# A change to a kernel

A Trainium2 kernel in Tile for eight cores. Each change is traced through the code before it is run; then its result is given, and at the end why.

## The inputs

From the reference program:

~~~python
kernel_name = 'mk_conv_seq_d2_conv_nchw512_3912d8'
~~~

The reference program's inputs, by name, type and shape, before any split over the cores:

~~~text
x: bfloat16 [8, 512, 32, 32]
L0_conv_Wq: bfloat16 [512, 512]
L0_conv_bq: bfloat16 [512]
L0_conv_Wk: bfloat16 [512, 512]
L0_conv_bk: bfloat16 [512]
L0_conv_Wv: bfloat16 [512, 512]
L0_conv_bv: bfloat16 [512]
L0_conv_Wo: bfloat16 [512, 512]
L0_conv_bo: bfloat16 [512]
L0_conv_Wsp: bfloat16 [8, 512]
L0_conv_bsp: bfloat16 [8]
L0_conv_Wse1: bfloat16 [32, 512]
L0_conv_bse1: bfloat16 [32]
L0_conv_Wse2: bfloat16 [512, 32]
L0_conv_bse2: bfloat16 [512]
L0_conv_gamma: bfloat16 [512]
L0_conv_beta: bfloat16 [512]
L1_conv_PE: bfloat16 [32, 32, 32]
L1_conv_Wq: bfloat16 [256, 512]
L1_conv_bq: bfloat16 [256]
L1_conv_Wk: bfloat16 [256, 512]
L1_conv_bk: bfloat16 [256]
L1_conv_Wv: bfloat16 [512, 512]
L1_conv_bv: bfloat16 [512]
L1_conv_W1: bfloat16 [512, 512]
L1_conv_b1: bfloat16 [512]
L1_conv_W2: bfloat16 [512, 512]
L1_conv_b2: bfloat16 [512]
~~~

## The kernel

This version passes the check below.

~~~python
import math
from contextlib import ExitStack
import ml_dtypes
import numpy as np
from concourse import bass, mybir
from concourse.libnrt import PhysicalAddress, get_dma_mask_from_physical, logical_to_physical_core_id
BF = mybir.dt.bfloat16
F32 = mybir.dt.float32
AF = mybir.ActivationFunctionType
OP = mybir.AluOpType
AX = mybir.AxisListType
NT = 8
CT = 4
H = 8
def input_shard_spec():
    return {"x": (("core_a", "core_b", "hbm"), None, None, None)}
def _pool_tables():
    n = np.arange(1024)
    r, c = n // 32, n % 32
    pm = np.zeros((1024, 49), np.float32)
    up = np.zeros((49, 1024), np.float32)
    for i in range(7):
        r0, r1 = math.floor(i * 32 / 7), math.ceil((i + 1) * 32 / 7)
        for j in range(7):
            c0, c1 = math.floor(j * 32 / 7), math.ceil((j + 1) * 32 / 7)
            pm[(r >= r0) & (r < r1) & (c >= c0) & (c < c1), i * 7 + j] = 1.0
    cell = (r * 7 // 32) * 7 + (c * 7 // 32)
    up[cell, n] = 1.0
    return pm, up
SCALE0 = 0.125
SCALE1 = 1.0 / math.sqrt(32.0)
def send_piece(tc, cc, sem, dst_ap, src_ap, first, stores):
    for arm in tc.SwitchCoreId([mybir.EngineType.Pool, mybir.EngineType.SP], n=256):
        rank = arm.logical % 8
        if rank == 0:
            if first:
                cc.wait_entry_barrier(synchronizes=dst_ap(None))
            inc = 0
            for r in range(1, 8):
                src = logical_to_physical_core_id(arm.logical + r, arm.node_id_4, trn_type="TRN2")
                inc += bin(get_dma_mask_from_physical(src, arm.pa.phys)).count("1")
            cc.wait_inc(sem, inc, acquire=dst_ap(None))
            stores()
        else:
            dst = logical_to_physical_core_id(arm.logical - rank, arm.node_id_4, trn_type="TRN2")
            pa = PhysicalAddress.from_phys(dst, node_id=arm.node_id_4)
            cc.remote_dma(dst_ap(rank), src_ap, remote_sem=sem, pid=pa.pnc, routing_id=pa.rid,
                          dma_engine_mask=get_dma_mask_from_physical(arm.pa.phys, dst))
def kernel(tc, ins, outs):
    nc = tc.nc
    out = outs[0]
    pm_np, up_np = _pool_tables()
    pm_d = nc.inline_tensor(np.ascontiguousarray(pm_np.reshape(8, 128, 49).transpose(1, 0, 2)), name="pm_tab")
    up_d = nc.inline_tensor(up_np.astype(ml_dtypes.bfloat16), name="up_tab")
    id_d = nc.inline_tensor(np.eye(128).astype(ml_dtypes.bfloat16), name="id_tab")
    hm_np = np.zeros((128, 2), np.float32)
    for i in range(2):
        hm_np[(np.arange(128) % 64) // 32 == i, i] = 1.0
    hmask_d = nc.inline_tensor(hm_np, name="hmask_tab")
    def mm(*a, **k):
        return tc.keep_in_program_order(nc.tensor.matmul(*a, **k))
    def pin(inst, on=True):
        return tc.keep_in_program_order(inst) if on else inst
    def trn(*a):
        return tc.keep_in_program_order(nc.tensor.transpose(*a))
    with ExitStack() as es:
        cp = es.enter_context(tc.sbuf_pool(name="const", bufs=1))
        ep = es.enter_context(tc.sbuf_pool(name="epool", bufs=14))
        sp = es.enter_context(tc.sbuf_pool(name="small", bufs=2))
        ps_av = es.enter_context(tc.psum_pool(name="ps_av", bufs=1))
        ps0 = ExitStack()
        ps_s = ps0.enter_context(tc.psum_pool(name="ps_s0", bufs=2))
        ps_pj = ps0.enter_context(tc.psum_pool(name="ps_pj", bufs=2))
        def slot(dt=F32):
            return ps_s.tile([128, 2, 512] if dt == F32 else [128, 4, 512], dt, tag="s", name="s")
        bsrc = ["pj"]
        flip = [0]
        def bank(dt=F32):
            shape = [128, 1, 512] if dt == F32 else [128, 2, 512]
            if bsrc[0] == "pj":
                return ps_pj.tile(shape, dt, tag="pj", name="pj")
            if bsrc[0] == "av":
                flip[0] ^= 1
                return ps_av.tile(shape, dt, tag=f"av{flip[0]}", name="pj")
            return slot(dt)
        def accs():
            return [ps_av.tile([128, 512], F32, tag=f"av{j}", name=f"av{j}") for j in range(2)]
        xs = cp.tile([128, CT, 1024], BF, name="xs", tag="tx")
        xin = ins["x"].rearrange("b (t p) h w -> p (b t) (h w)", p=128)
        for t in range(CT):
            (nc.sync if t % 2 == 0 else nc.scalar).dma_start(out=xs[:, t, :], in_=xin[:, t, :])
        wse1 = cp.tile([32, 512], BF, name="wse1")
        nc.sync.dma_start(out=wse1[:], in_=ins["L0_conv_Wse1"][:, :])
        ident = cp.tile([128, 128], BF, name="ident")
        nc.scalar.dma_start(out=ident[:], in_=id_d[:, :])
        wse2 = cp.tile([128, CT, 32], BF, name="wse2")
        nc.scalar.dma_start(out=wse2[:], in_=ins["L0_conv_Wse2"].rearrange("(t p) j -> p t j", p=128))
        wT = {}
        for nm in ["L0_conv_Wq", "L0_conv_Wk", "L0_conv_Wv", "L0_conv_Wo", "L1_conv_Wq", "L1_conv_Wk",
                   "L1_conv_Wv", "L1_conv_W1", "L1_conv_W2"]:
            ro = ins[nm].shape[0]
            w = cp.tile([128, CT, ro], BF, name="wT_" + nm, tag="tw_" + nm)
            nc.sync.dma_start_transpose(out=w[:, :, :], in_=ins[nm][:, :])
            wT[nm] = w
        col = {}
        vcols = {}
        def load_vecs(tag, vecs):
            n = sum(k for _, k in vecs)
            vrow = cp.tile([n, 128], BF, name="vrow" + tag)
            o = 0
            for name, k in vecs:
                if k == 2:
                    for c in range(2):
                        for d in range(2):
                            nc.gpsimd.dma_start(out=vrow[o:o + 2, d * 64 + c * 32:d * 64 + c * 32 + 32],
                                                in_=ins[name].rearrange("(k c d e) -> c d k e", k=2, c=2, d=2)[c, d])
                else:
                    nc.gpsimd.dma_start(out=vrow[o:o + k, :], in_=ins[name].rearrange("(k p) -> k p", p=128))
                col[name] = (tag, o)
                o += k
            return vrow
        def turn_vecs(tag, vrow):
            n = vrow.shape[0]
            p = bank(BF)
            trn(p[:, 0, 0:n], vrow[:, :], ident[0:n, 0:n])
            vcols[tag] = cp.tile([128, n], F32, name="vcol" + tag)
            nc.vector.tensor_copy(vcols[tag][:], p[:, 0, 0:n])
        def vc(name, t, k=1):
            tag, o = col[name]
            return vcols[tag][:, o + t:o + t + k]
        def vcd(name, t):
            tag, o = col[name]
            return vcols[tag][:, bass.ds(t + o, 1)]
        vrow_a = load_vecs("a", [("L0_conv_bse2", 4), ("L0_conv_bq", 4), ("L0_conv_bk", 4)])
        bse1 = cp.tile([32, 1], BF, name="bse1")
        nc.gpsimd.dma_start(out=bse1[:], in_=ins["L0_conv_bse1"].rearrange("(p f) -> p f", f=1))
        wsp = cp.tile([8, 512], BF, name="wsp")
        nc.gpsimd.dma_start(out=wsp[:], in_=ins["L0_conv_Wsp"][:, :])
        rows = cp.tile([1, 512 * 2 + 8], BF, name="rows")
        nc.gpsimd.dma_start(out=rows[:, 1024:1032], in_=ins["L0_conv_bsp"].rearrange("(o f) -> o f", o=1))
        pm = cp.tile([128, NT, 49], F32, name="pm", tag="toT")
        nc.gpsimd.dma_start(out=pm[:], in_=pm_d[:, :, :])
        up = cp.tile([49, 1024], BF, name="up")
        nc.gpsimd.dma_start(out=up[:], in_=up_d[:, :])
        vrow_b = load_vecs("b", [("L0_conv_bv", 4), ("L0_conv_gamma", 4), ("L0_conv_beta", 4), ("L1_conv_b1", 4),
                                 ("L1_conv_b2", 4), ("L1_conv_bq", 2), ("L1_conv_bk", 2)])
        for i, nm in enumerate(["L0_conv_bo", "L1_conv_bv"]):
            nc.gpsimd.dma_start(out=rows[:, 512 * i:512 * (i + 1)], in_=ins[nm].rearrange("(o f) -> o f", o=1))
        hmask = cp.tile([128, 2], F32, name="hmask")
        nc.gpsimd.dma_start(out=hmask[:], in_=hmask_d[:, :])
        k1 = cp.tile([128, 2, 1024], BF, name="k1")
        def load_pe():
            for t in range(2):
                for j in range(4):
                    nc.gpsimd.dma_start(out=k1[32 * j:32 * j + 32, t, :], in_=ins["L1_conv_PE"].rearrange("d h w -> d (h w)"))
        load_pe()
        ones = cp.tile([1, 128], BF, name="ones")
        nc.vector.memset(ones[:], 1.0)
        onesc = cp.tile([128, 1], F32, name="onesc")
        nc.vector.memset(onesc[:], 1.0)
        e8 = cp.tile([1, 128], BF, name="e8")
        nc.vector.memset(e8[:], 0.0)
        nc.vector.memset(e8[:, 8:9], 1.0)
        xpow = cp.tile([128, 1], F32, name="xpow")
        nc.vector.memset(xpow[:], -0.5)
        mrow = cp.tile([128, 1024], BF, name="mrow")
        mv = cp.tile([128, CT, 128], BF, name="mv")
        psum_x = cp.tile([128, CT], F32, name="psum_x")
        xf = cp.tile([128, CT, 1024], BF, name="xf", tag="txf")
        for t in range(CT):
            nc.vector.tensor_scalar(xf[:, t, :], xs[:, t, :], 1.0, 0.0, OP.mult, OP.add, accum_out=psum_x[:, t:t + 1])
        w_ps = slot(BF)
        for t in range(CT):
            trn(w_ps[:, 0, t * 32:(t + 1) * 32], wse1[:, t * 128:(t + 1) * 128], ident[0:32, 0:32])
        for t in range(CT):
            trn(w_ps[0:32, 2, t * 128:(t + 1) * 128], wse2[:, t, :], ident[:, :])
        wse1T = cp.tile([128, CT, 32], BF, name="wse1T")
        nc.scalar.copy(wse1T[:], w_ps[:, 0, 0:128].rearrange("p (t k) -> p t k", t=CT))
        wse2T = cp.tile([32, 512], BF, name="wse2T")
        nc.scalar.copy(wse2T[:], w_ps[0:32, 2, :])
        turn_vecs("a", vrow_a)
        w3_ps = slot(BF)
        for t in range(CT):
            trn(w3_ps[:, 0, t * 8:t * 8 + 8], wsp[:, t * 128:(t + 1) * 128], ident[0:8, 0:8])
        wspT = cp.tile([128, CT, 8], BF, name="wspT")
        nc.scalar.copy(wspT[:], w3_ps[:, 0, 0:32].rearrange("p (t k) -> p t k", t=CT))
        pooled = cp.tile([128, CT], BF, name="pooled")
        nc.vector.tensor_scalar(pooled[:], psum_x[:], 1.0 / 1024, None, OP.mult)
        h_ps = slot()
        for t in range(CT):
            mm(h_ps[0:32, 0, 0:1], wse1T[:, t, :], pooled[:, t:t + 1], start=t == 0, stop=t == CT - 1)
        h1 = cp.tile([32, 1], BF, name="h1")
        nc.vector.tensor_scalar(h1[:], h_ps[0:32, 0, 0:1], bse1[:], 0.0, OP.add, OP.max)
        for t in range(CT):
            mm(h_ps[:, 1, t:t + 1], wse2T[:, t * 128:(t + 1) * 128], h1[:], start=True, stop=True)
        cw = cp.tile([128, CT], F32, name="cw")
        nc.vector.tensor_tensor(cw[:], h_ps[:, 1, 0:CT], vc("L0_conv_bse2", 0, 4), OP.add)
        nc.scalar.activation(cw[:], cw[:], AF.Tanh, scale=0.5)
        nc.vector.tensor_scalar(cw[:], cw[:], 0.5, 0.5, OP.mult, OP.add)
        for t in (0, 3, 1, 2):
            if t == 3:
                nc.scalar.activation(xf[:, t, :], xs[:, t, :], AF.Copy, scale=cw[:, t:t + 1])
            else:
                nc.vector.tensor_scalar(xf[:, t, :], xs[:, t, :], cw[:, t:t + 1], None, OP.mult)
        sp_ps = slot()
        for n in range(NT):
            for t in range(CT):
                mm(sp_ps[:, 0, n * 8:n * 8 + 8], xs[:, t, n * 128:(n + 1) * 128], wspT[:, t, :],
                   start=(n == 0 and t == 0), stop=False, skip_group_check=True)
        for n in range(NT):
            mm(sp_ps[:, 0, n * 8:n * 8 + 8], ones[:, 0:128], rows[:, 1024:1032], start=False, stop=True, skip_group_check=True)
        th = cp.tile([128, 64], F32, name="th")
        nc.scalar.activation(th[:], sp_ps[:, 0, 0:64], AF.Tanh, scale=0.5)
        mgb = cp.tile([49, 8], BF, name="mgb")
        mtok = cp.tile([128, NT, H], F32, name="mtok")
        minv = cp.tile([128, NT, H], F32, name="minv")
        def mask_cells():
            p = bank()
            for n in range(NT):
                mm(p[0:49, 0, 0:8], pm[:, n, :], th[:, n * 8:n * 8 + 8], start=n == 0, stop=n == NT - 1)
            nc.vector.tensor_scalar(mgb[:], p[0:49, 0, 0:8], 0.0, None, OP.is_gt)
        def mask_tokens():
            p = bank()
            for n in range(NT):
                mm(p[:, 0, n * 8:n * 8 + 8], up[:, n * 128:(n + 1) * 128], mgb[:], start=True, stop=True)
            nc.vector.tensor_copy(mtok[:], p[:, 0, 0:64].rearrange("p (n h) -> p n h", n=NT))
            nc.vector.tensor_copy(v0[:, :, :, 64:65], mtok[:].unsqueeze(3))
            nc.vector.tensor_scalar(minv[:], mtok[:], -1.0, 1.0, OP.mult, OP.add)
        def mask_rows():
            nc.vector.memset(mrow[:], 1.0)
            for c in range(2):
                p = bank()
                mm(p[0:8, 0, :], mgb[:], up[:, c * 512:(c + 1) * 512], start=True, stop=True)
                nc.vector.tensor_scalar(mrow[0:8, c * 512:(c + 1) * 512], p[0:8, 0, :], -1.0, 1.0, OP.mult, OP.add)
        qk0 = cp.tile([128, 2, CT, 1024], BF, name="qk0", tag="tqk0")
        q0, k0 = qk0[:, 0], qk0[:, 1]
        v01 = cp.tile([128, NT * H * 65 + NT * 512], BF, name="v01", tag="tv01")
        v0 = v01[:, 0:NT * H * 65].rearrange("p (m h d) -> p m h d", m=NT, h=H)
        v1 = v01[:, NT * H * 65:].rearrange("p (m c) -> p m c", m=NT)
        est = cp.tile([128, 16, 2, 512], BF, name="est", tag="tbig")
        X1 = cp.tile([128, CT, 1024], BF, name="X1")
        qz = cp.tile([128, 2, 2, 1024], BF, name="qz")
        oT = cp.tile([128, CT, 1024], BF, name="oT", tag="toT")
        u9 = cp.tile([128, 512], BF, name="u9")
        bvb = cp.tile([128, 512], BF, name="bvb")
        wqk1 = {}
        dens = cp.tile([128, 128], F32, name="dens")
        denall = dens[:, 0:64].rearrange("p (a t j n) -> p a t j n", a=2, t=CT, j=2)
        tot0 = dens[:, 64:96].rearrange("p (h m j) -> p h m j", h=CT, m=4)
        sum1 = dens[:, 96:128].rearrange("p (h m j) -> p h m j", h=CT, m=4)
        sum0 = cp.tile([128, CT, 4, 2, 2], F32, name="sum0")
        def hsl(a):
            return slice(a * 512, (a + 1) * 512)
        def proj0(p, b, dst, w, bn, t, c, act=False):
            for ct in range(CT):
                mm(p[:, b, :], wT[w][:, ct, t * 128:(t + 1) * 128], xf[:, ct, hsl(c)], start=ct == 0, stop=ct == CT - 1)
            yield
            if act:
                nc.scalar.activation(dst[:, t, hsl(c)], p[:, b, :], AF.Identity, bias=vc(bn, t))
            else:
                nc.vector.tensor_scalar(dst[:, t, hsl(c)], p[:, b, :], vc(bn, t), None, OP.add)
        def q_0(p, b, t, c, act=False):
            return proj0(p, b, q0, "L0_conv_Wq", "L0_conv_bq", t, c, act)
        def k_0(p, b, t, c, act=False):
            return proj0(p, b, k0, "L0_conv_Wk", "L0_conv_bk", t, c, act)
        def v_0(p, b, m):
            for ct in range(CT):
                mm(p[:, b, :], xf[:, ct, m * 128:(m + 1) * 128], wT["L0_conv_Wv"][:, ct, :], start=ct == 0, stop=ct == CT - 1)
            yield
            mb = mtok[:, m, :].unsqueeze(2).to_broadcast([128, H, 64])
            nc.vector.tensor_tensor(v0[:, m, :, 0:64], p[:, b, :].rearrange("p (h d) -> p h d", h=H), mb, OP.mult)
            vdone.add(m)
        vdone = set()
        def mean_rows(p, b):
            xmean = cp.tile([128, CT], BF, name="xmean")
            nc.vector.tensor_tensor(xmean[:], pooled[:], cw[:], OP.mult)
            for t in range(CT):
                for ct in range(CT):
                    mm(p[:, b, t:t + 1], wT["L0_conv_Wv"][:, ct, t * 128:(t + 1) * 128], xmean[:, ct:ct + 1],
                       start=ct == 0, stop=ct == CT - 1)
            yield
            nc.vector.memset(mv[:], 0.0)
            for t in range(CT):
                for j in range(2):
                    nc.vector.tensor_copy(mv[64 * j:64 * j + 64, t, 2 * t + j:2 * t + j + 1], p[64 * j:64 * j + 64, b, t:t + 1])
                nc.vector.tensor_copy(mv[:, t, 8:9], vc("L0_conv_bv", t))
        def u_rows(p, b):
            for ct in range(CT):
                mm(p[:, b, :], mv[:, ct, :], wT["L0_conv_Wo"][:, ct, :], start=ct == 0, stop=False)
            mm(p[:, b, :], e8[:], rows[:, 0:512], start=False, stop=True)
            yield
            nc.vector.tensor_copy(u9[:], p[:, b, :])
        def bv_rows(p, b):
            mm(p[:, b, :], ones[:, 0:128], rows[:, 512:1024], start=True, stop=True)
            yield
            nc.vector.tensor_copy(bvb[:], p[:, b, :])
        def prep_l1():
            for nm in ("L1_conv_Wq", "L1_conv_Wk"):
                w = cp.tile([128, CT, 256], BF, name="wp_" + nm)
                src = wT[nm][:].rearrange("p t (k c d e) -> p t k c d e", k=2, c=2, d=2)
                dst = w[:].rearrange("p t (k d c e) -> p t k d c e", k=2, c=2, d=2)
                for t in range(CT):
                    for k in range(2):
                        for c in range(2):
                            nc.gpsimd.tensor_copy(dst[:, t, k, :, c, :], src[:, t, k, c, :, :])
                wqk1[nm] = w
            start_qk()
        def start_qk():
            for t in range(2):
                for i in range(2):
                    nc.vector.tensor_scalar(qz[:, t, i, :], k1[:, t, :], vc("L1_conv_bq", t), hmask[:, i:i + 1], OP.add, OP.mult)
                nc.vector.tensor_scalar(k1[:, t, :], k1[:, t, :], vc("L1_conv_bk", t), None, OP.add)
        at = {}
        atT = {}
        yn = {}
        def half_tiles(a):
            at[a] = cp.tile([128, 4, 512], BF, name=f"at{a}", tag="tat")
            atT[a] = cp.tile([128, CT, 512], BF, name=f"atT{a}", tag=f"tatT{a}")
            yn[a] = cp.tile([128, 4, 512], BF, name=f"yn{a}", tag="tyn")
        def s_0(u):
            a, t, m = u
            s = slot()
            ms = slice(m * 128, (m + 1) * 128)
            for j in range(2):
                mm(s[:, j, :], k0[64 * j:64 * j + 64, t, ms], q0[64 * j:64 * j + 64, t, hsl(a)], start=True, stop=True)
            e = ep.tile([128, 2, 512], BF, tag="e", name="e")
            nc.scalar.activation(e[:], s[:], AF.Exp, scale=SCALE0)
            return e
        def av_0(a, t, m, e, av):
            for n in range(4):
                for j in range(2):
                    mm(av[j][:, n * 65:n * 65 + 65], e[:, j, n * 128:(n + 1) * 128], v0[:, m, 2 * t + j, :],
                       start=(m == 0 and n == 0), stop=m == NT - 1, skip_group_check=True)
        def fin_0(a, t, av):
            den = denall[:, a, t]
            mi = minv[:, 4 * a:4 * a + 4, 2 * t:2 * t + 2].rearrange("p n h -> p h n")
            mk = mtok[:, 4 * a:4 * a + 4, 2 * t:2 * t + 2].rearrange("p n h -> p h n")
            avv = [av[j][:, 0:260].rearrange("p (n d) -> p n d", n=4) for j in range(2)]
            r = sp.tile([128, 2, 4], F32, tag="r", name="r")
            for j in range(2):
                nc.vector.tensor_tensor(den[:, j], avv[j][:, :, 64], mi[:, j], OP.add)
            nc.vector.reciprocal(r[:], den)
            nc.vector.tensor_tensor(r[:], r[:], mk, OP.mult)
            for j in range(2):
                h = 2 * t + j
                nc.vector.tensor_tensor(at[a][:, :, h * 64:(h + 1) * 64], avv[j][:, :, 0:64],
                                        r[:, j].unsqueeze(2).to_broadcast([128, 4, 64]), OP.mult)
        def tr_at(p, b, a, t):
            for n in range(4):
                trn(p[:, b, n * 128:(n + 1) * 128], at[a][:, n, t * 128:(t + 1) * 128], ident[:])
            yield
            pin(nc.vector.tensor_copy(atT[a][:, t, :], p[:, b, :]), a == 1)
        def wo_ln(p, b, a, n):
            ns = slice((4 * a + n) * 128, (4 * a + n + 1) * 128)
            y = p[:, b, :]
            mm(y, mrow[:, ns], u9[:], start=True, stop=False, skip_group_check=True)
            for ct in range(CT):
                mm(y[:, ct * 128:(ct + 1) * 128], xf[:, ct, ns], ident[:], start=False, stop=False, skip_group_check=True)
            for ct in range(CT):
                mm(y, atT[a][:, ct, n * 128:(n + 1) * 128], wT["L0_conv_Wo"][:, ct, :], start=False, stop=ct == CT - 1, skip_group_check=True)
            yield
            yield from norm(y, yn[a][:, n, :], a == 1)
        def norm(y, dst, on=False):
            st = sp.tile([128, 6], F32, tag="st", name="st")
            pin(nc.vector.bn_stats(st[:], y), on)
            mvv = sp.tile([128, 2], F32, tag="mvv", name="mvv")
            pin(nc.vector.bn_aggr(mvv[:], st[:]), on)
            rs = sp.tile([128, 1], F32, tag="rs", name="rs")
            pin(nc.vector.tensor_scalar(rs[:], mvv[:, 1:2], 1e-5, None, OP.add), on)
            nc.gpsimd.tensor_tensor(rs[:], rs[:], xpow[:], OP.pow)
            yield
            pin(nc.vector.tensor_scalar(dst, y, mvv[:, 0:1], rs[:], OP.subtract, OP.mult), on)
        def tr_x1(p, b, a, ct):
            for n in range(4):
                trn(p[:, b, n * 128:(n + 1) * 128], yn[a][:, n, ct * 128:(ct + 1) * 128], ident[:])
            yield
            pin(nc.vector.tensor_scalar(X1[:, ct, hsl(a)], p[:, b, :], vc("L0_conv_gamma", ct), vc("L0_conv_beta", ct), OP.mult, OP.add), a == 1)
        def proj1(p, b, nm, t, c):
            for ct in range(CT):
                mm(p[:, b, :], wqk1[nm][:, ct, t * 128:(t + 1) * 128], X1[:, ct, hsl(c)], start=ct == 0, stop=ct == CT - 1)
        def q_1(p, b, t, c):
            proj1(p, b, "L1_conv_Wq", t, c)
            yield
            for i in range(2):
                qd = qz[:, t, i, hsl(c)]
                nc.vector.scalar_tensor_tensor(qd, p[:, b, :], hmask[:, i:i + 1], qd, OP.mult, OP.add)
        def k_1(p, b, t, c):
            proj1(p, b, "L1_conv_Wk", t, c)
            yield
            nc.vector.tensor_tensor(k1[:, t, hsl(c)], p[:, b, :], k1[:, t, hsl(c)], OP.add)
        def v_1(p, b, m):
            for ct in range(CT):
                mm(p[:, b, :], X1[:, ct, m * 128:(m + 1) * 128], wT["L1_conv_Wv"][:, ct, :], start=ct == 0, stop=ct == CT - 1)
            yield
            pin(nc.vector.tensor_tensor(v1[:, m, :], p[:, b, :], bvb[:], OP.add), m < 4)
        def s_1pair(hp, m, c, e):
            t, i = divmod(hp, 2)
            s = slot()
            ms = slice(m * 128, (m + 1) * 128)
            for j in range(2):
                mm(s[:, j, :], k1[64 * j:64 * j + 64, t, ms], qz[64 * j:64 * j + 64, t, i, hsl(c)], start=True, stop=True)
            nc.scalar.activation(e, s[:], AF.Exp, scale=SCALE1)
        def sums(hp, m, e, part):
            for j in range(2):
                jk = sp.tile([128, 512], BF, tag="jk", name="jk")
                nc.vector.tensor_scalar(jk[:], e[:, j, :], 1.0, 0.0, OP.mult, OP.add, accum_out=sum0[:, hp, m, j, part:part + 1])
        def s_1full(hp, m):
            t, i = divmod(hp, 2)
            ms = slice(m * 128, (m + 1) * 128)
            s = [slot(), slot()]
            for c in range(2):
                for j in range(2):
                    mm(s[j][:, c, :], k1[64 * j:64 * j + 64, t, ms], qz[64 * j:64 * j + 64, t, i, hsl(c)], start=True, stop=True)
            es_ = []
            for j in range(2):
                e = ep.tile([128, 2, 512], BF, tag="e", name="e")
                nc.scalar.activation(e[:], s[j][:], AF.Exp, scale=SCALE1, accum_out=sum1[:, hp, m - 4, j:j + 1])
                es_.append(e)
            return es_
        vn = {}
        def vscale0(hp):
            sm = sp.tile([128, 4, 2], F32, tag="sm", name="sm")
            nc.vector.tensor_tensor(tot0[:, hp], sum0[:, hp, :, :, 0], sum0[:, hp, :, :, 1], OP.add)
            nc.vector.reciprocal(sm[:], tot0[:, hp])
            w = cp.tile([128, 8, 2, 64], BF, tag="tw_L1_conv_W" + "qk"[hp % 2], name="vn")
            nc.vector.tensor_tensor(w[:, 0:4], v1[:, 0:4, hp * 128:(hp + 1) * 128].rearrange("p m (h d) -> p m h d", h=2),
                                    sm[:].unsqueeze(3).to_broadcast([128, 4, 2, 64]), OP.mult)
            vn[hp] = w
        def vscale1(hp, m):
            sm = sp.tile([128, 2], F32, tag="sm1", name="sm1")
            nc.vector.reciprocal(sm[:], sum1[:, hp, m - 4, :])
            nc.vector.tensor_tensor(vn[hp][:, m], v1[:, m, hp * 128:(hp + 1) * 128].rearrange("p (h d) -> p h d", h=2),
                                    sm[:].unsqueeze(2).to_broadcast([128, 2, 64]), OP.mult)
        def av_1(hp, m, ea, eb, av):
            for c in range(2):
                for j, e in enumerate((ea[c], eb[c])):
                    mm(av[c][64 * j:64 * j + 64, :], vn[hp][:, m, j, :], e, start=m == 0, stop=m == NT - 1)
        def fin_1(hp, c, av, act):
            (nc.scalar.copy if act else nc.vector.tensor_copy)(oT[:, hp, hsl(c)], av[c][:])
        def chunk(*work, dt=F32):
            if bsrc[0] != "s" and (dt == F32 or len(work) > 2):
                per = 1 if dt == F32 else 2
                for i in range(0, len(work), per):
                    p = bank(dt)
                    parts = [f(p, b, *args) for b, (f, *args) in enumerate(work[i:i + per])]
                    for g in parts:
                        next(g)
                    for g in parts:
                        for _ in g:
                            pass
                return
            p = bank(dt)
            parts = [f(p, b, *args) for b, (f, *args) in enumerate(work)]
            for g in parts:
                next(g)
            for g in parts:
                for _ in g:
                    pass
        half_tiles(0)
        L0U = [(a, t, m) for a in range(2) for t in range(CT) for m in range(NT)]
        held = {}
        def begin(key, *w, dt=F32):
            def run():
                p = bank(dt)
                held[key] = [f(p, b, *args) for b, (f, *args) in enumerate(w)]
                for g in held[key]:
                    next(g)
            return run
        def step(*keys):
            def run():
                for k in keys:
                    for g in held[k]:
                        next(g, None)
            return run
        def work(*w, dt=F32):
            return lambda: chunk(*w, dt=dt)
        bg = {
            0: [work((v_0, 0), (v_0, 1))],
            1: [work((k_0, 1, 0), (k_0, 1, 1))],
            2: [work((q_0, 1, 0), (v_0, 2))],
            3: [work((v_0, 3), (v_0, 4))],
            4: [work((v_0, 5),)],
            5: [work((v_0, 6), (k_0, 2, 0))],
            6: [work((v_0, 7), (k_0, 2, 1))],
            7: [work((q_0, 2, 0),)],
            8: [work((k_0, 3, 0),), lambda: turn_vecs("b", vrow_b)],
            9: [work((k_0, 3, 1),), prep_l1],
            10: [work((q_0, 3, 0),)],
            12: [mask_rows, work((tr_at, 0, 0), (tr_at, 0, 1), dt=BF)],
            13: [work((q_0, 0, 1),)],
            14: [work((mean_rows,),), work((bv_rows,),)],
            15: [work((u_rows,),)],
            16: [lambda: half_tiles(1), work((q_0, 1, 1),)],
            17: [work((tr_at, 0, 2), (tr_at, 0, 3), dt=BF)],
            18: [work((wo_ln, 0, 0),)],
            19: [work((wo_ln, 0, 1),)],
            20: [work((wo_ln, 0, 2),)],
            21: [work((wo_ln, 0, 3),)],
            22: [work((q_0, 2, 1),)],
            23: [work(*[(tr_x1, 0, ct) for ct in range(CT)], dt=BF)],
            24: [work((k_1, 0, 0),)],
            25: [work((q_1, 0, 0),)],
            26: [work((q_0, 3, 1),)],
            27: [work((k_1, 1, 0),)],
            28: [work((q_1, 1, 0),)],
            29: [work((tr_at, 1, 0), (tr_at, 1, 1), dt=BF), work((v_1, 0),)],
            30: [work((tr_at, 1, 2), dt=BF), work((v_1, 1),)],
            32: [begin("v", (v_1, 2), (v_1, 3))],
            33: [work((tr_at, 1, 3), dt=BF), step("v")],
            34: [begin(0, (wo_ln, 1, 0)), begin(1, (wo_ln, 1, 1)), step(0, 1, 0)],
            35: [begin(2, (wo_ln, 1, 2)), step(1, 2)],
            36: [begin(3, (wo_ln, 1, 3)), step(2, 3, 3)],
            38: [work(*[(tr_x1, 1, ct) for ct in range(CT)], dt=BF)],
            39: [work((q_1, 0, 1),)],
            40: [work((k_1, 0, 1),), work((v_1, 4),)],
            41: [work((v_1, 5),)],
            42: [work((v_1, 6),), work((v_1, 7),)],
            43: [work((q_1, 1, 1),)],
            45: [work((k_1, 1, 1),)],
        }
        def pump(i):
            for f in bg.pop(i, ()):
                f()
        pend = []
        cur = {}
        def do_av0(limit, keep):
            n = 0
            while pend and n < limit and len(pend) > keep and pend[0][2] in vdone:
                a, t, m, e = pend.pop(0)
                if m == 0:
                    if n:
                        pump(ses)
                    cur["av"] = accs()
                av_0(a, t, m, e, cur["av"])
                if m == NT - 1:
                    fin_0(a, t, cur["av"])
                n += 1
        ses = 0
        chunk((q_0, 0, 0), (k_0, 0, 0, True))
        for s_i in range(32):
            for u in L0U[2 * s_i:2 * s_i + 2]:
                pend.append((*u, s_0(u)))
            if s_i == 0:
                mask_cells()
                chunk((k_0, 0, 1, True),)
                mask_tokens()
            do_av0(3, 2)
            pump(ses)
            ses += 1
        ps0.close()
        ps_s = es.enter_context(tc.psum_pool(name="ps_s1", bufs=3))
        bsrc[0] = "s"
        for s_i in range(8):
            for k in range(2):
                hp, m = divmod(2 * s_i + k, 4)
                s_1pair(hp, m, 0, est[:, hp * 4 + m])
            do_av0(2, 0)
            pump(ses)
            if s_i == 0:
                bsrc[0] = "av"
            if s_i >= 6:
                for m in (2 * s_i - 12, 2 * s_i - 11):
                    sums(0, m, est[:, m], 0)
            ses += 1
        assert not pend
        eb = {}
        def av_step(hp, m):
            a0, a1 = (est[:, hp * 4 + m], eb[hp, m]) if m < 4 else eb[hp, m]
            if m < 4:
                av_1(hp, m, (a0[:, 0, :], a1[:, 0, :]), (a0[:, 1, :], a1[:, 1, :]), cur["av"])
            else:
                av_1(hp, m, (a0[:, 0, :], a0[:, 1, :]), (a1[:, 0, :], a1[:, 1, :]), cur["av"])
        for hp in range(CT):
            for s_i in range(2):
                for m in (2 * s_i, 2 * s_i + 1):
                    e = ep.tile([128, 2, 512], BF, tag="e", name="e")
                    s_1pair(hp, m, 1, e[:])
                    eb[hp, m] = e
                    sums(hp, m, e, 1)
                if hp:
                    av_step(hp - 1, 4 + s_i)
                pump(ses)
                ses += 1
            vscale0(hp)
            for m in range(4, 8):
                eb[hp, m] = s_1full(hp, m)
                vscale1(hp, m)
                if hp and m < 6:
                    av_step(hp - 1, m + 2)
                if m == 5:
                    pump(ses)
                    bsrc[0] = "s"
                    if hp:
                        for c in range(2):
                            fin_1(hp - 1, c, cur["av"], False)
                    cur["av"] = accs()
                if hp < CT - 1:
                    sums(hp + 1, m - 4, est[:, hp * 4 + m], 0)
                for mm_ in ({6: (0, 1, 2), 7: (3, 4, 5)} if hp == CT - 1 else {6: (0, 1), 7: (2, 3)}).get(m, ()):
                    av_step(hp, mm_)
                pump(ses)
                ses += 1
        mj = sp.tile([1, 1], F32, tag="mj", name="mj")
        tc.keep_in_program_order(nc.scalar.activation(mj[:], xpow[0:1, :], AF.Mish))
        w1p = slot()
        def w1_q0(cts):
            for ct in cts:
                for oc in range(CT):
                    mm(w1p[:, oc // 2, (oc % 2) * 256:(oc % 2) * 256 + 256], wT["L1_conv_W1"][:, ct, oc * 128:(oc + 1) * 128],
                       oT[:, ct, 0:256], start=ct == 0 and oc % 2 == 0, stop=ct == CT - 1, skip_group_check=True)
        ea, ebb = eb[CT - 1, 6]
        av_1(CT - 1, 6, (ea[:, 0, :], ea[:, 1, :]), (ebb[:, 0, :], ebb[:, 1, :]), cur["av"])
        w1_q0(range(CT - 1))
        ea, ebb = eb[CT - 1, 7]
        av_1(CT - 1, 7, (ea[:, 0, :], ea[:, 1, :]), (ebb[:, 0, :], ebb[:, 1, :]), cur["av"])
        assert not bg, bg
        for qt, f in enumerate((nc.vector.tensor_copy, nc.vector.tensor_copy, nc.scalar.copy, nc.scalar.copy)):
            f(oT[:, CT - 1, qt * 256:(qt + 1) * 256], cur["av"][qt // 2][:, (qt % 2) * 256:(qt % 2) * 256 + 256])
        tc.keep_in_program_order(nc.tensor.addr_align(256, 0, 0))
        w1_q0((CT - 1,))
        good = cp.tile([128, 128], F32, name="good")
        cnt = cp.tile([128, 1], F32, name="cnt")
        nc.vector.tensor_scalar(good[:], dens[:], 1e-25, None, OP.is_ge)
        nc.vector.scalar_tensor_tensor(good[:], dens[:], 1e25, good[:], OP.is_le, OP.mult, accum_out=cnt[:])
        fp = slot()
        mm(fp[0:1, 0, 0:1], cnt[:], onesc[:], start=True, stop=True)
        flag = cp.tile([1, 1], mybir.dt.int32, name="flag")
        nc.vector.tensor_scalar(flag[:], fp[0:1, 0, 0:1], 16383.5, None, OP.is_lt)
        def safe_all():
            ssb = cp.tile([128, 1024], F32, name="ssb", tag="tw_L0_conv_Wq")
            e2 = cp.tile([128, 2, 1024], BF, name="e2", tag="tw_L0_conv_Wk")
            e, eT = e2[:, 0, :], e2[:, 1, :]
            fa, fb, fc, fd = (x[:].rearrange("p a n -> p (a n)") for x in (at[1], yn[1], atT[0], atT[1]))
            kst, xst, hst = fa[:, 0:1024], fa[:, 1024:1536], fa[:, 1536:2048]
            bm = [fb[:, 0:1024], fb[:, 1024:2048]]
            vst = fc[:, 0:1040].rearrange("p (m j d) -> p m j d", m=NT, j=2)
            qst, ob, mst, kmb = (fc[:, 1040 + 128 * k:1168 + 128 * k] for k in range(4))
            ynb, xb, qs2 = fd[:, 0:512], fd[:, 512:1024], fd[:, 1024:2048]
            wst = fb[:, 0:512]
            def flat(ap):
                return ap.rearrange("p a n -> p (a n)")
            def four(ap):
                return ap.rearrange("p (a n) -> p a n", a=CT)
            load_pe()
            start_qk()
            with tc.For_i(0, CT) as t:
                nc.scalar.copy(kst, k0[:, bass.ds(t, 1), :].rearrange("p a n -> p (a n)"))
                nc.vector.tensor_copy(vst, v0[:, :, bass.ds(2 * t, 2), :])
                for j in range(2):
                    nc.vector.tensor_scalar(ob, ident[:, bass.ds(2 * t + j, 1)].to_broadcast([128, 128]), -8e9, None, OP.mult)
                    p = slot()
                    for c in range(2):
                        mm(p[:, c, :], ob, mrow[:, hsl(c)], start=True, stop=True)
                    nc.vector.tensor_copy(bm[j], flat(p[:]))
                with tc.For_i(0, NT) as n:
                    nc.scalar.copy(qst, flat(q0[:, bass.ds(t, 1), bass.ds(n * 128, 128)]))
                    for j in range(2):
                        rw = slice(64 * j, 64 * j + 64)
                        s = slot()
                        for c in range(2):
                            mm(s[:, c, :], qst[rw], kst[rw, hsl(c)], start=True, stop=True)
                        nc.vector.tensor_tensor(ssb[:], flat(s[:]), bm[j], OP.add)
                        mx = sp.tile([128, 1], F32, tag="mx", name="mx")
                        nc.vector.tensor_reduce(mx[:], ssb[:], AX.X, OP.max)
                        nc.vector.tensor_scalar(mx[:], mx[:], -SCALE0, None, OP.mult)
                        nc.scalar.activation(e, ssb[:], AF.Exp, bias=mx[:], scale=SCALE0)
                        pt = slot(BF)
                        for mb in range(NT):
                            trn(pt[:, mb // 4, (mb % 4) * 128:(mb % 4) * 128 + 128], e[:, mb * 128:(mb + 1) * 128], ident[:])
                        nc.vector.tensor_copy(eT, flat(pt[:, 0:2, :]))
                        o = accs()[0]
                        for mb in range(NT):
                            mm(o[:, 0:65], eT[:, mb * 128:(mb + 1) * 128], vst[:, mb, j, :], start=mb == 0, stop=mb == NT - 1)
                        r = sp.tile([128, 1], F32, tag="rr", name="rr")
                        nc.vector.tensor_tensor(r[:], o[:, 64:65], flat(minv[:, bass.ds(n, 1), bass.ds(2 * t + j, 1)]), OP.add)
                        nc.vector.reciprocal(r[:], r[:])
                        nc.vector.tensor_tensor(r[:], r[:], flat(mtok[:, bass.ds(n, 1), bass.ds(2 * t + j, 1)]), OP.mult)
                        nc.vector.tensor_scalar(ob[:, 64 * j:64 * j + 64], o[:, 0:64], r[:], None, OP.mult)
                    pt = slot(BF)
                    trn(pt[:, 0, 0:128], ob, ident[:])
                    nc.vector.tensor_copy(hm[:, bass.ds(t, 1), bass.ds(n * 128, 128)], pt[:, 0:1, 0:128])
            with tc.For_i(0, NT) as n:
                ns = bass.ds(n * 128, 128)
                nc.scalar.copy(four(xst), xf[:, :, ns])
                nc.scalar.copy(four(hst), hm[:, :, ns])
                nc.scalar.copy(mst, mrow[:, ns])
                y = slot()[:, 0, :]
                mm(y, mst, u9[:], start=True, stop=False, skip_group_check=True)
                for ct in range(CT):
                    mm(y[:, ct * 128:(ct + 1) * 128], xst[:, ct * 128:(ct + 1) * 128], ident[:], start=False, stop=False, skip_group_check=True)
                for ct in range(CT):
                    mm(y, hst[:, ct * 128:(ct + 1) * 128], wT["L0_conv_Wo"][:, ct, :], start=False, stop=ct == CT - 1, skip_group_check=True)
                for _ in norm(y, ynb):
                    pass
                pt = slot(BF)
                for ct in range(CT):
                    trn(pt[:, 0, ct * 128:(ct + 1) * 128], ynb[:, ct * 128:(ct + 1) * 128], ident[:])
                for ct in range(CT):
                    nc.vector.tensor_scalar(xb[:, ct * 128:(ct + 1) * 128], pt[:, 0, ct * 128:(ct + 1) * 128],
                                            vc("L0_conv_gamma", ct), vc("L0_conv_beta", ct), OP.mult, OP.add)
                nc.scalar.copy(X1[:, :, ns], four(xb))
                p = slot()
                for w, nm in enumerate(("L1_conv_Wq", "L1_conv_Wk")):
                    for t in range(2):
                        for ct in range(CT):
                            mm(p[:, 0, (2 * w + t) * 128:(2 * w + t) * 128 + 128], wqk1[nm][:, ct, t * 128:(t + 1) * 128],
                               xb[:, ct * 128:(ct + 1) * 128], start=w + t + ct == 0, stop=ct == CT - 1, skip_group_check=True)
                for ct in range(CT):
                    mm(p[:, 1, :], xb[:, ct * 128:(ct + 1) * 128], wT["L1_conv_Wv"][:, ct, :], start=ct == 0, stop=ct == CT - 1)
                pq, pk = (p[:, 0, 256 * w:256 * w + 256].rearrange("p (t n) -> p t n", t=2) for w in range(2))
                for i in range(2):
                    qd = qz[:, :, i, ns]
                    nc.vector.scalar_tensor_tensor(qd, pq, hmask[:, i:i + 1], qd, OP.mult, OP.add)
                nc.vector.tensor_tensor(k1[:, :, ns], pk, k1[:, :, ns], OP.add)
                nc.vector.tensor_tensor(v1[:, bass.ds(n, 1), :], p[:, 1:2, :], bvb[:].unsqueeze(1), OP.add)
            qv = qz[:].rearrange("p t i n -> p (t i) n")
            with tc.For_i(0, 2) as t:
                nc.scalar.copy(kst, flat(k1[:, bass.ds(t, 1), :]))
                with tc.For_i(0, 2) as i:
                    nc.scalar.copy(qs2, flat(qv[:, bass.ds(2 * t + i, 1), :]))
                    nc.vector.memset(ssb[:], 0.0)
                    with tc.For_i(0, NT) as m:
                        nc.scalar.copy(kmb, kst[:, bass.ds(m * 128, 128)])
                        for j in range(2):
                            s = slot()
                            for c in range(2):
                                mm(s[:, c, :], kmb[64 * j:64 * j + 64], qs2[64 * j:64 * j + 64, hsl(c)], start=True, stop=True)
                            mx = sp.tile([128, 1], F32, tag="mx", name="mx")
                            nc.vector.tensor_reduce(mx[:], flat(s[:]), AX.X, OP.max)
                            nc.vector.tensor_scalar(mx[:], mx[:], -SCALE1, None, OP.mult)
                            sm = sp.tile([128, 1], F32, tag="rr", name="rr")
                            nc.scalar.activation(e2[:, j, :], flat(s[:]), AF.Exp, bias=mx[:], scale=SCALE1, accum_out=sm[:])
                            nc.vector.reciprocal(sm[:], sm[:])
                            nc.vector.tensor_scalar(ob[:, 64 * j:64 * j + 64], flat(v1[:, bass.ds(m, 1), bass.ds((4 * t + 2 * i + j) * 64, 64)]),
                                                    sm[:], None, OP.mult)
                        o = slot()
                        for j in range(2):
                            for c in range(2):
                                mm(o[64 * j:64 * j + 64, c, :], ob[:, 64 * j:64 * j + 64], e2[:, j, hsl(c)], start=True, stop=True)
                        nc.vector.tensor_tensor(ssb[:], ssb[:], flat(o[:]), OP.add)
                    nc.vector.tensor_copy(flat(oT[:, bass.ds(2 * t + i, 1), :]), ssb[:])
            for w, src in (("L1_conv_W1", oT), ("L1_conv_W2", hm)):
                with tc.For_i(0, CT) as oc:
                    nc.vector.tensor_copy(four(wst), wT[w][:, :, bass.ds(oc * 128, 128)])
                    p = slot()
                    for ct in range(CT):
                        mm(p[:, 0, :], wst[:, ct * 128:(ct + 1) * 128], src[:, ct, 0:512], start=ct == 0, stop=ct == CT - 1)
                    if src is oT:
                        nc.scalar.activation(flat(hm[:, bass.ds(oc, 1), 0:512]), p[:, 0, :], AF.Mish, bias=vcd("L1_conv_b1", oc))
                    else:
                        nc.vector.scalar_tensor_tensor(flat(fin[0][:, bass.ds(oc, 1), :]), p[:, 0, 0:256], vcd("L1_conv_b2", oc),
                                                       flat(X1[:, bass.ds(oc, 1), 0:256]), OP.add, OP.add)
        hm = cp.tile([128, CT, 1024], BF, name="hm", tag="tx")
        fin01 = cp.tile([128, 2, CT, 256], BF, name="fin01", tag="tw_L0_conv_Wv")
        fin = [fin01[:, 0], fin01[:, 1]]
        big = cp.tile([128, 2, 7, CT, 256], BF, name="recv01", tag="tbig")
        rt = [[ep.tile([128, CT, 256], BF, tag="e", name="recv") for _ in range(7)] for _ in range(2)]
        recv = [[big[:, q, r] for r in range(7)] for q in range(2)] + [[x[:] for x in q] for q in rt]
        def quarter(w, src, qt, ocs, evac):
            p = slot()
            qs = slice(qt * 256, (qt + 1) * 256)
            for ct in range(CT):
                for i, oc in enumerate(ocs):
                    mm(p[:, i // 2, (i % 2) * 256:(i % 2) * 256 + 256], wT[w][:, ct, oc * 128:(oc + 1) * 128], src[:, ct, qs],
                       start=ct == 0 and i % 2 == 0, stop=ct == CT - 1, skip_group_check=True)
            for i, oc in enumerate(ocs):
                evac(oc, qs, p[:, i // 2, (i % 2) * 256:(i % 2) * 256 + 256])
        def w1(qt):
            quarter("L1_conv_W1", oT, qt, range(CT), lambda oc, qs, po: nc.scalar.activation(
                hm[:, oc, qs], po, AF.Mish, bias=vc("L1_conv_b1", oc)))
        def w2(qt, ocs=range(CT)):
            quarter("L1_conv_W2", hm, qt, ocs, lambda oc, qs, po: nc.vector.scalar_tensor_tensor(
                fin[qt][:, oc, :], po, vc("L1_conv_b2", oc), X1[:, oc, qs], OP.add, OP.add))
        with tc.collective(replica_groups=[list(range(8))], shared_outs=[big[:]] + [x[:] for q in rt for x in q], sems=6) as cc:
            npiece = [0]
            def send(qt, ocs=range(CT)):
                qs = slice(qt * 256, (qt + 1) * 256)
                os_ = slice(ocs[0], ocs[-1] + 1)
                def stores():
                    for r in range(8):
                        nc.sync.dma_start(
                            out=out[r].rearrange("(t p) h w -> p t (h w)", p=128)[:, os_, qs],
                            in_=fin[qt][:, os_] if r == 0 else recv[qt][r - 1][:, os_])
                def dst(rank):
                    if rank is None:
                        return [big[:, qt, :, os_]] if qt < 2 else [x[:, os_] for x in recv[qt]]
                    return recv[qt][rank - 1][:, os_].rearrange("p t n -> p (t n)")
                send_piece(tc, cc, cc.sems[npiece[0]], dst, fin[qt][:, os_].rearrange("p t n -> p (t n)"), npiece[0] == 0, stores)
                npiece[0] += 1
            for oc in range(CT):
                nc.scalar.activation(hm[:, oc, 0:256], w1p[:, oc // 2, (oc % 2) * 256:(oc % 2) * 256 + 256],
                                     AF.Mish, bias=vc("L1_conv_b1", oc))
            w2(0, (0, 1))
            w2(0, (2, 3))
            w1(1)
            bad = nc.values_load(flag[0:1, 0:1], min_val=0, max_val=1,
                                 skip_runtime_bounds_check_because="the flag is a comparison result, 0 or 1")
            with tc.If(bad > 0, preferred_fallthrough_block=False):
                safe_all()
            fin23 = cp.tile([128, 2, CT, 256], BF, name="fin23", tag="tat")
            fin += [fin23[:, 0], fin23[:, 1]]
            send(0, (0, 1))
            send(0, (2, 3))
            w2(1, (0, 1))
            w2(1, (2, 3))
            send(1)
            w1(2)
            w1(3)
            w2(2, (0, 1))
            w2(2, (2, 3))
            send(2)
            w2(3, (0, 1))
            send(3, (0, 1))
            w2(3, (2, 3))
            send(3, (2, 3))
~~~

## The check

Each version is built for the chip and then run in the instruction-level simulator with its race detector on. The run must end, and the outputs must be finite and agree with the reference within bounds. A version can fail by a data race, a semaphore race, a deadlock, NaN or inf, wrong values, a read of memory that it has not written, or a refusal by the build. The simulator fills memory that was never written with NaN and refuses most reads of bytes that still belong to an earlier tile. Tile gives a tile its slot at its first write; tiles of one tag take their slots in the order in which the code first writes them, while other ready work may be reordered; a deadlock over slots is found when the kernel is built.

## Change 1, to the kernel above

~~~diff
--- before.py
+++ after.py
@@ -357,6 +357,8 @@
             for ct in range(CT):
                 mm(y[:, ct * 128:(ct + 1) * 128], xf[:, ct, ns], ident[:], start=False, stop=False, skip_group_check=True)
             for ct in range(CT):
+                if ct == CT - 1 and a == 1:
+                    yield
                 mm(y, atT[a][:, ct, n * 128:(n + 1) * 128], wT["L0_conv_Wo"][:, ct, :], start=False, stop=ct == CT - 1, skip_group_check=True)
             yield
             yield from norm(y, yn[a][:, n, :], a == 1)
@@ -472,6 +474,8 @@
                     for g in held[k]:
                         next(g, None)
             return run
+        def src(to):
+            return lambda: bsrc.__setitem__(0, to)
         def work(*w, dt=F32):
             return lambda: chunk(*w, dt=dt)
         bg = {
@@ -505,12 +509,12 @@
             28: [work((q_1, 1, 0),)],
             29: [work((tr_at, 1, 0), (tr_at, 1, 1), dt=BF), work((v_1, 0),)],
             30: [work((tr_at, 1, 2), dt=BF), work((v_1, 1),)],
-            32: [begin("v", (v_1, 2), (v_1, 3))],
-            33: [work((tr_at, 1, 3), dt=BF), step("v")],
-            34: [begin(0, (wo_ln, 1, 0)), begin(1, (wo_ln, 1, 1)), step(0, 1, 0)],
-            35: [begin(2, (wo_ln, 1, 2)), step(1, 2)],
-            36: [begin(3, (wo_ln, 1, 3)), step(2, 3, 3)],
-            38: [work(*[(tr_x1, 1, ct) for ct in range(CT)], dt=BF)],
+            32: [],
+            33: [begin(0, (wo_ln, 1, 0), (wo_ln, 1, 1)), src("av"), work((tr_at, 1, 3), dt=BF)],
+            34: [begin(2, (wo_ln, 1, 2)), step(0, 0), begin(3, (wo_ln, 1, 3))],
+            35: [step(2, 3, 2, 3, 0, 2, 3)],
+            36: [src("s"), begin("v", (v_1, 2), (v_1, 3)), step("v")],
+            38: [work(*[(tr_x1, 1, ct) for ct in range(CT)], dt=BF), src("av")],
             39: [work((q_1, 0, 1),)],
             40: [work((k_1, 0, 1),), work((v_1, 4),)],
             41: [work((v_1, 5),)],
@@ -556,8 +560,6 @@
                 s_1pair(hp, m, 0, est[:, hp * 4 + m])
             do_av0(2, 0)
             pump(ses)
-            if s_i == 0:
-                bsrc[0] = "av"
             if s_i >= 6:
                 for m in (2 * s_i - 12, 2 * s_i - 11):
                     sums(0, m, est[:, m], 0)
~~~

### Trace

1. The diff, hunk by hunk.
 - `wo_ln`: with `a == 1`, a new `yield` before the `ct == 3` matmul. It touches the PSUM accumulator `y`, `atT[1]`, and the number of `next` calls needed.
 - New helper `src(to)`: sets `bsrc[0]`, which picks the PSUM pool.
 - Table `bg`, entries 32 to 38: `v_1` for m = 2, 3 moves to 36; `wo_ln` 0 and 1 share one bank request at 33; `wo_ln` 2 and 3 start at 34; the steps are reordered. Touched: tags `s`, `av0`, `av1`, and the `sp` tags `st`, `mvv`, `rs`.
 - The main loop loses `if s_i == 0: bsrc[0] = "av"`.

2. Count of generator steps. For `a == 1`, `wo_ln` now stops (i) before the last Wo matmul, (ii) after it, (iii) inside `norm` after the `pow`; a further `next` ends it with the apply. `begin` reaches (i), so three steps are needed. Key 0 gets `step(0, 0)` at 34 and one at 35: three. Keys 2 and 3 each occur three times in `step(2, 3, 2, 3, 0, 2, 3)`. All four complete. With `a == 0` the condition is false and `chunk` drains as before.

3. Does `wo_ln` read `atT[1]` before it is written? The first part reads ct 0 to 2, copied at entries 29 and 30. Column 3 comes from `work((tr_at, 1, 3), dt=BF)` at 33, which precedes `step(0, 0)` at 34 and every later last matmul. Its source `at[1]` needs `fin_0(1, 3, ...)`. Counting `pend`: the 64 units are drained down to 2 by session 31, so session 32's `do_av0(2, 0)` runs m = 6 and 7 and then `fin_0`, before pump 32. The data order is good.

4. PSUM sources. After `ps0.close()`, `bsrc[0] = "s"`, and pump 32 is empty. At 33, `begin(0, ...)` takes one `s` tile `[128, 2, 512]` F32, a bank for each generator. `src("av")` then gives `tr_at` a one-bank `[128, 2, 512]` BF tile. At 34, `begin(2)` takes the other `av` tag and `begin(3)` takes the tag of the `tr_at` tile, already evacuated by a traced copy. Both are released by the applies at 35. At 36 the source returns to `s`; at 38 four BF transposes use `b` = 0..3 of a `[128, 4, 512]` BF tile, which fits two banks. `src("av")` follows, so entry 39 onward is as before. The accumulators `accs()` come only at m = 5 of hp = 0.

5. Accumulation bits. Is an open sum cleared while held across the new yield? The Trainium skill's PSUM page says that a `first_mm` clears the whole bank on its quadrants. The two halves of key 0 are in separate banks, keys 2 and 3 are in `av0` and `av1`, and `tr_at` uses an `av` bank before it is handed on. No other start flag reaches an open group's bank. This closes.

6. Does the held `s` tile starve the three `s` slots? From 33 to 35 it keeps one slot, and sessions 34 and 35 each request two more tiles through `s_1pair`. The allocator takes from a pool of free slots, so the other two can alternate, each being freed by its `Exp`. Whether a strict rotation would be used is not visible in the code; the point is left without weight.

7. Small tiles in `norm`: `sp = ... bufs=2`, tags `st`, `mvv`, `rs`. `mvv` is written by `bn_aggr(mvv[:], st[:])` and last read by `nc.vector.tensor_scalar(dst, y, mvv[:, 0:1], rs[:], ...)`, after the internal yield. `rs` lives until the same apply. So each generator between (iii) and its end holds one `mvv` and one `rs`.
 - Before the change: pump 34 `step(0, 1, 0)` opens norm 0, norm 1, then applies 0. Pump 35 `step(1, 2)` applies 1, opens 2. Pump 36 `step(2, 3, 3)` applies 2, opens and applies 3. At most two are live, equal to `bufs=2`.
 - After: pump 34 `step(0, 0)`. The first pass runs both last matmuls; the second pass opens norm 0 and norm 1. Two `mvv` and two `rs` are live, both slots of each tag taken.
 - Pump 35: `2`, `3` run the last matmuls. The second `2` opens norm 2: a third `mvv`. The second `3` opens a fourth. Only afterwards does `0` issue the applies of 0 and 1.

8. Can the scheduler lift apply 0 ahead of `bn_aggr` of norm 2? For `a == 1` the call is `norm(y, yn[a][:, n, :], a == 1)`, so `on` is true and `pin` passes `bn_stats`, `bn_aggr`, the epsilon add and the apply through `tc.keep_in_program_order`. All are VectorE instructions. In traced order `bn_aggr` of norm 2 precedes apply 0, and the pin holds that order.

9. The cycle, then. `bn_aggr` of norm 2 is the first write of the third `mvv` tile and needs a slot. Slots are held by norms 0 and 1. Release of either needs its apply, the last reader. The apply is pinned behind `bn_aggr` of norm 2 on the same engine. Could `st` be the place instead? `st` is finished at `bn_aggr`, so it recycles; the stop is at `mvv`, with `rs` the same. `mvv` is `[128, 2]` F32 under its own tag, so no other tag supplies a slot.

10. Remaining places. `yn[1]` uses tag `tyn`, unchanged. Moving `v_1` for m = 2, 3 to 36 still precedes `vscale0` at hp = 0, and `begin("v")` plus one step finishes its add. The `bvb` bias is written at 14. The name `src` is shadowed only by locals in `prep_l1`, `safe_all`, `quarter` and `send_piece`; no harm.

11. Weighing. Data order, banks and step counts close. The fault is certain on every schedule: three live `mvv` tiles against two slots, with the releasing apply pinned behind the waiting write. A slot deadlock is found when the kernel is built, before any value is computed. The forecast is a deadlock at `bn_aggr` of `wo_ln(1, 2)`.

Verdict before the run: it deadlocks (chance of passing: 4 in 100).

### Result

The version deadlocked.

~~~text
concourse.bass_interp.DeadlockException: Deadlock detected!
Tile mvv_1738 (needed by I-1739, InstBNStatsAggregate from kernel.py::369) is waiting for a slot of tag 'mvv' (without tag= or offset=, a tile's tag is its name) of pool 'small' (bufs=2); all of that tag's slots are held by mvv_1705, mvv_1712.
If the tiles on a line above must be live at the same time, raise bufs= for their tag or give some of them another tag.
Core 0, ins I-1741, InstTensorScalarPtr from kernel.py::371 deadlocked waiting for instruction I-1739, InstBNStatsAggregate from kernel.py::369 to complete in instruction I-1741
Core 0, ins I-1742, InstTensorTensor from kernel.py::372 deadlocked waiting for instruction I-1741, InstTensorScalarPtr from kernel.py::371 to complete in instruction I-1742
Core 0, ins I-1744, InstBNStats from kernel.py::367 deadlocked waiting for instruction I-1741, InstTensorScalarPtr from kernel.py::371 to start in instruction I-1744
Core 0, ins I-1746, InstBNStatsAggregate from kernel.py::369 deadlocked waiting for instruction I-1744, InstBNStats from kernel.py::367 to complete in instruction I-1746
Core 0, ins I-1746, InstBNStatsAggregate from kernel.py::369 deadlocked waiting for instruction I-1739, InstBNStatsAggregate from kernel.py::369 to start in instruction I-1746
Core 0, ins I-1748, InstTensorScalarPtr from kernel.py::371 deadlocked waiting for instruction I-1746, InstBNStatsAggregate from kernel.py::369 to complete in instruction I-1748
Core 0, ins I-1748, InstTensorScalarPtr from kernel.py::371 deadlocked waiting for instruction I-1741, InstTensorScalarPtr from kernel.py::371 to start in instruction I-1748
Core 0, ins I-1749, InstTensorTensor from kernel.py::372 deadlocked waiting for instruction I-1748, InstTensorScalarPtr from kernel.py::371 to complete in instruction I-1749
Core 0, ins I-1750, InstTensorScalarPtr
~~~

## Trying a fix

Steps 7 to 9 found this fault. The message names it: `mvv_1738`, wanted by I-1739 of norm 2, finds both slots of pool `small` held by `mvv_1705` and `mvv_1712`, the tiles of norms 0 and 1, whose applies entry 35 traces later.

~~~diff
--- before.py
+++ after.py
@@ -513,5 +513,5 @@
             33: [begin(0, (wo_ln, 1, 0), (wo_ln, 1, 1)), src("av"), work((tr_at, 1, 3), dt=BF)],
             34: [begin(2, (wo_ln, 1, 2)), step(0, 0), begin(3, (wo_ln, 1, 3))],
-            35: [step(2, 3, 2, 3, 0, 2, 3)],
+            35: [step(2, 3, 0, 2, 3, 2, 3)],
             36: [src("s"), begin("v", (v_1, 2), (v_1, 3)), step("v")],
             38: [work(*[(tr_x1, 1, ct) for ct in range(CT)], dt=BF), src("av")],
~~~

Key 0 now applies norms 0 and 1 before norms 2 and 3 open, so at most two `mvv` and two `rs` tiles live at once. Every generator still gets three steps, and the last matmuls of 2 and 3 keep their place. No space is added. A PSUM slot fault over the held `s` tile could still have been hidden, but the other two slots can alternate, each being freed by its `Exp`, so that risk is small. Chance of passing: 91 in 100.

The patched version passed the check.

The run confirms that moving key 0's applies ahead of norms 2 and 3 removes the deadlock, and that no fault behind it fails the check; it was not run on a chip. The patch cures the fault. It gives up opening norms 2 and 3 before the applies of 0 and 1. More slots for `mvv` and `rs` would be another place to mend, not tried.

## Why change 1 failed

The deciding rule is that a tile takes its slot at its first write and a tag of pool `small` owns `bufs=2` slots; it comes from the check's text and the message. It closes a cycle here because `pin` holds the applies of norms 0 and 1 behind `bn_aggr` of norm 2. Before the change, the order of the steps in entries 34 to 36 protected these lines: an apply always came before a third norm opened.

On a chip. The build stops while the instructions are being ordered, so no program exists and nothing reaches a chip.

The trace in hindsight. Steps 7 to 9 decided it, and they hold.

Step 6 left open whether the held `s` tile starves its three slots. The patched version keeps that tile from entry 33 until key 0's applies at pump 35, after session 35's `s_1pair` requests. Its pass shows that this hold does not starve the tag there.

To carry over. When steps are reordered and their instructions are kept in program order, count for each tag the tiles between first write and last use against `bufs`. Where the count is larger, check that the use that releases a slot is not ordered after the write that needs it.
